# A change to a kernel

A Trainium2 kernel in raw Bass. Each change is traced through the code before it is run; then its result is given, and at the end why.

## The inputs

From the reference program:

~~~python
kernel_name = 'mk_xattn_ffn_d1_seqx_r2_69ca5d'
~~~

The reference program's inputs, by name, type and shape:

~~~text
x: float32 [1, 4096, 512]
ctx_768: float32 [1, 3202, 384]
mask_BxS_bf1: bool [1, 4096]
mask_BxS2_bf1: bool [1, 3202]
L0_xattn_Wq: float32 [512, 128]
L0_xattn_Wk: float32 [384, 128]
L0_xattn_Wv: float32 [384, 512]
L0_xattn_W_film_in: float32 [512, 1024]
L0_xattn_b_film_in: float32 [1024]
L0_xattn_W_film_out: float32 [512, 1024]
L0_xattn_b_film_out: float32 [1024]
L0_xattn_g_norm_in: float32 [512]
L0_xattn_b_norm_in: float32 [512]
L0_xattn_g_norm_out: float32 [512]
L0_xattn_b_norm_out: float32 [512]
L0_xattn_g_ffn: float32 [512]
L0_xattn_b_ffn: float32 [512]
L0_xattn_W1: float32 [512, 2048]
L0_xattn_b1: float32 [2048]
L0_xattn_W2: float32 [2048, 512]
L0_xattn_b2: float32 [512]
L0_xattn_log_dt: float32 [512]
L0_xattn_A_re: float32 [512, 64]
L0_xattn_A_im: float32 [512, 64]
L0_xattn_C_re: float32 [512, 64]
L0_xattn_C_im: float32 [512, 64]
L0_xattn_D_skip: float32 [512]
L0_xattn_mod_gate: float32 []
L0_ffn_w1: float32 [2048, 512]
L0_ffn_conv_w: float32 [2048, 1, 3]
L0_ffn_conv_b: float32 [2048]
L0_ffn_w2: float32 [512, 2048]
~~~

## The kernel

This version passes the check below. Parts that the changes do not touch are left out, as marked.

~~~python
import math
from contextlib import ExitStack
import numpy as np
import concourse.bass as bass
from concourse import mybir
F32 = mybir.dt.float32
BF16 = mybir.dt.bfloat16
F32R = mybir.dt.float32r
I32 = mybir.dt.int32
U8 = mybir.dt.uint8
ALU = mybir.AluOpType
ACT = mybir.ActivationFunctionType
AX = mybir.AxisListType
P = 128
T, D = 4096, 512
G, DV = 3202, 384
H, DH = 4, 32
# ... lines 18 to 20 left out
NS = 64
TILES = T // P
GC = -(-G // P)
GLAST = G - (GC - 1) * P
DC = D // P
# ... lines 26 to 39 left out
    def sb(name, shape, dt=F32):
        return scope.enter_context(nc.sbuf_tensor(name, shape, dt))
# ... lines 42 to 54 left out
        last = nc.vector.bn_aggr(mv[:, k, :], stats[:, k, :])
# ... lines 56 to 60 left out
        last = nc.vector.tensor_scalar(out[:, k, :], x[:, k, :], mv[:, k, 0:1], rstd[:, k:k + 1],
                                       ALU.subtract, ALU.mult)
    return last
def key_rows(h):
    at = h % 2 * 2 * DH
    return slice(at, at + DH), slice(at + DH, at + 2 * DH), slice(h * DH, (h + 1) * DH)
def prepare_attention(nc, sem, const, a, KT, dram):
    scope, sb, ps = phase_scope(nc)
    ident, eps = const["ident"], const["eps"]
# ... lines 70 to 72 left out
    with scope:
# ... lines 74 to 93 left out
        with nc.Block() as block:
# ... lines 95 to 111 left out
            def _(pool):
# ... lines 113 to 119 left out
                def store_queries(m, b):
                    q = 2 * m + b
                    pool.wait_ge(s["q_copied"], q + 2)
                    pool.dma_start(dram["qt"][:, :, bass.ts(q, QUAD * P)].rearrange("c p t -> p c t"), qt[:, b].bitcast(F32)).then_inc(s["q_stored"], 16)
# ... lines 124 to 177 left out
            def _(act):
# ... lines 179 to 181 left out
                def copy_x(q):
                    act.wait_ge(s["xt_turned"], q + 1)
                    nc.scalar.activation(xtT[:], tp[:], ACT.Copy).then_inc(s["xtT_ready"], 1)
# ... lines 185 to 189 left out
                for q in range(cquads + 1):
                    w = QUAD * P if q < cquads else P + GLAST
                    act.wait_ge(s["cx_turned"], q + 3)
                    nc.scalar.activation(cxT[:, :, 0:w], tp[:, 0:VC, 0:w], ACT.Copy).then_inc(s["cxT_ready"], 1)
                    act.wait_ge(s["k_done"], q + 1)
                    for h in range(H):
                        high, _, src = key_rows(h)
                        last = nc.scalar.activation(KT[high, h // 2, q * BANK:q * BANK + w], kp[src, 0:w], ACT.Copy)
                    last.then_inc(s["k_high"], 1)
            @block.tensor
            def _(pe):
                pe.sem_inc(s["cx_turned"], 2)
                pe.wait_ge(s["weights_in"], 32)
                with pe.Fori(0, quads // 2) as i:
                    for b in range(2):
                        q = 2 * i + b
                        pe.wait_ge(s["xt_ready"], q + 1)
                        for c in range(DC):
                            for k in range(QUAD):
                                last = nc.tensor.transpose(tp[:, c, k * P:(k + 1) * P], xt[:, b, k, c * P:(c + 1) * P],
                                                           ident[:])
# ... lines 211 to 217 left out
                for q in range(cquads + 1):
# ... lines 219 to 221 left out
                    for c in range(VC):
                        for k, n in parts:
                            last = nc.tensor.transpose(tp[:, c, k * P:k * P + n], cx[0:n, q % 2, k, c * P:(c + 1) * P],
                                                       ident[0:n, 0:n])
# ... lines 226 to 233 left out
def attention(nc, sem, const, a, KT, dram):
    scope, sb, ps = phase_scope(nc)
    ident, ones = const["ident"], const["ones"]
    with scope:
# ... lines 238 to 282 left out
        with nc.Block() as block:
            @block.sync
            def _(sp):
                qd = dram["qt"].rearrange("c (p e d) t -> e d c p t", e=2, d=DH)
                def load_queries(n):
                    for e in range(2):
                        for r in range(2):
                            at = (2 * e + r) * DH
                            sp.dma_start(q[at:at + DH].bitcast(F32), qd[e, :, :, :, bass.ts(n, P)]).then_inc(s["q_in"], 16)
                sp.dma_start(mask8, a["mask2"].partition_broadcast(P)).then_inc(s["mask_in"], 16)
                load_queries(0)
                sp.dma_start(tmask8[:], a["mask1"].rearrange("(n p) -> p n", p=P), allow_slow_non_contiguous=True).then_inc(s["mask_in"], 16)
# ... lines 295 to 322 left out
            def _(dve):
# ... lines 324 to 358 left out
                def thresholds(b, heads):
# ... lines 360 to 368 left out
                    at = slice(heads[0], heads[-1] + 1)
                    least = tops[:, b, at, TOP - 1]
                    nc.vector.tensor_scalar(margin[:, at], least, -1.0 - 2.0 ** -23, 2.0 ** -80, ALU.mult, ALU.add)
                    dve.drain()
                    nc.vector.scalar_tensor_tensor(below[:, at], least, -1.0 + 2.0 ** -23, margin[:, at], ALU.mult, ALU.max).then_inc(s["below_ready"], 1)
# ... lines 374 to 386 left out
                def turn(n, b, first=False):
                    segments(n, b, 1)
                    segments(n, b, 2)
                    if not first:
                        check(n - 1, 1 - b)
                    segments(n, b, 3)
                    if not first:
# ... lines 394 to 396 left out
                    if not first:
                        keep_top(n - 1, 1 - b, 2)
                    segments(n, b, 0)
                    if not first:
# ... lines 401 to 403 left out
                turn(0, 0, first=True)
# ... lines 405 to 414 left out
            def _(act):
# ... lines 416 to 423 left out
                def copy_scores(n, b, h, groups=range(HALVES)):
                    for k in groups:
                        act.wait_ge(s["score_done"], GROUPS * n + HALVES * ORDER.index(h) + k + 1)
                        w = min(2 * BANK, G - 2 * BANK * k)
                        nc.scalar.activation(S[:, b, h, 2 * BANK * k:2 * BANK * k + w],
                                             score[k % 2][:, :, :].rearrange("p c k -> p (c k)")[:, 0:w],
                                             ACT.Copy).then_inc(s["score_copied"], 1)
# ... lines 431 to 451 left out
                def copy_turned(n, b, g):
# ... lines 453 to 456 left out
                    if g < TURNS - 1:
                        nc.scalar.activation(attnT[:, e], tp[e][:], ACT.Copy).then_inc(s["turn_copied"], 1)
                    else:
                        nc.scalar.activation(attnT[:, e, 0:w - 1, :], tp[e][:, 0:w - 1, :], ACT.Copy)
                        nc.scalar.activation(attnT[0:GLAST, e, w - 1, :], tp[e][0:GLAST, w - 1, :], ACT.Copy).then_inc(s["turn_copied"], 1)
                def copy_context(n):
# ... lines 463 to 466 left out
                    nc.scalar.activation(u[:], up[:, 0:DV], ACT.Copy, scale=tmask[:, bass.ds(n, 1)]).then_inc(s["u_copied"], 1)
                    act.wait_ge(s["u_copied"], n + 2)
                    act.sem_inc(s["passed"], 1)
                    act.dma_start(dram["u"][bass.ts(n, P), :], u[:]).then_inc(s["u_stored"], 16)
# ... lines 471 to 538 left out
            def _(pe):
                pe.sem_inc(s["times_done"], 2)
                pe.wait_ge(s["expected_set"], 1)
                def scores(n, h, groups=range(HALVES), freed=None):
                    at = slice(h % 2 * 2 * DH, (h % 2 + 1) * 2 * DH)
                    if h == ORDER[0]:
                        pe.wait_ge(s["q_in"], 16 * 4 * (n + 1))
                    for k in groups:
# ... lines 547 to 549 left out
                        for j in range(2 * k, chunks_in(k)):
                            w = chunk(j).stop - chunk(j).start
                            for part in range(2):
                                last = nc.tensor.matmul(score[k % 2][:, j % 2, 0:w], lhsT=q[at, part, h // 2, :],
                                                        rhs=KT[at, h // 2, chunk(j)], start=(part == 0), stop=(part == 1))
# ... lines 555 to 559 left out
                def turn_attention(n, b, g):
# ... lines 561 to 563 left out
                    for c in range(4 * g, min(4 * g + 4, GC)):
                        w = P if c < GC - 1 else GLAST
                        last = nc.tensor.transpose(tp[e][0:w, c - 4 * g, :], S[:, b, 0, c * P:c * P + w], ident[:])
# ... lines 567 to 630 left out
def modulate(nc, sem, const, a, wf, fb, X, dram):
    scope, sb, ps = phase_scope(nc)
    with scope:
# ... lines 634 to 642 left out
        offset = sb("mod_offset", [P, D])
# ... lines 644 to 656 left out
        with nc.Block() as block:
            @block.sync
            def _(sp):
                sp.dma_start(gain[:], a["g_norm_in"].partition_broadcast(P)).then_inc(s["rows_in"], 16)
                sp.dma_start(offset[:], a["b_norm_in"].partition_broadcast(P)).then_inc(s["rows_in"], 16)
                with sp.Fori(0, TILES // 2) as i:
                    for b in range(2):
                        n = 2 * i + b
                        sp.wait_ge(s["xt_read"], n + 1)
                        sp.dma_start(xt[:, b], dram["xt"][bass.ts(n, P), :]).then_inc(s[f"in{b}"], 16)
                        sp.wait_ge(s["u_turned"], n + 1)
                        sp.dma_start(u[:, b], dram["u"][bass.ts(n, P), :]).then_inc(s[f"in{b}"], 16)
            @block.gpsimd
            def _(pool):
# ... lines 671 to 675 left out
                def affine(m, b):
# ... lines 677 to 679 left out
                    nc.gpsimd.tensor_tensor(xn[:, b], xn[:, b], offset[:], ALU.add).then_inc(s["affine"], 1)
# ... lines 681 to 735 left out
            def _(act):
                act.sem_inc(s["X_ready"], 2)
                def root(m, b):
                    act.wait_ge(s["std_wanted"], 2 * m + b + 1)
                    nc.scalar.activation(rstd[:], mv[:, 1:2], ACT.Sqrt, bias=const["eps"][:, 0:1]).then_inc(s["std_ready"], 1)
                def copy_u(m, b):
                    act.wait_ge(s["u_turned"], 2 * m + b + 3)
                    nc.scalar.activation(uT[:, b, 0], tp[b][:], ACT.Copy).then_inc(s["uT_high"], 1)
                def high_x(m, b):
# ... lines 745 to 748 left out
                    nc.scalar.activation(xm_parts[:, b, 0], xm[:, b], ACT.Copy).then_inc(s["xm_high"], 1)
                def copy_x(m, b):
# ... lines 751 to 753 left out
                    nc.scalar.activation(x_by_channel[:, :, bass.ds(n, 1)], rp[b][:].unsqueeze(2), ACT.Copy).then_inc(s["X_ready"], 1)
# ... lines 755 to 769 left out
            def _(pe):
                pe.sem_inc(s["u_turned"], 2)
                pe.sem_inc(s["reversed"], 2)
                def turn_u(m, b):
                    pe.wait_ge(s[f"in{b}"], 32 * (m + 1))
                    for c in range(VC):
                        last = nc.tensor.transpose(tp[b][:, c, :], u[:, b, c * P:(c + 1) * P], const["ident"][:])
# ... lines 777 to 815 left out
CHUNKS = TILES
PART = 32
POWERS = 4
KROW = 2 * P
def layer_weights(nc, sem, const, a, W, root, wf, fb, X, mean, dram):
    scope, sb, ps = phase_scope(nc)
# ... lines 822 to 824 left out
    with scope:
# ... lines 826 to 837 left out
        offset = sb("lw_offset", [P, DC])
# ... lines 839 to 863 left out
        with nc.Block() as block:
            @block.sync
            def _(sp):
# ... lines 867 to 880 left out
                sp.dma_start(offset[:], a["b_ffn"].rearrange("(c p) -> p c", p=P), allow_slow_non_contiguous=True).then_inc(s["bias_in"], 16)
# ... lines 882 to 926 left out
            def _(pe):
                pe.wait_ge(s["in"], 16 * 5)
                pe.wait_ge(s["row_set"], 1)
                for e in range(2):
                    at = slice(NS * e, NS * (e + 1))
                    for j in range(4):
                        for c in range(DC):
                            nc.tensor.matmul(pin[at, j // 2, j % 2, NS * c:NS * (c + 1)], lhsT=raw[:, j, c, :],
                                             rhs=const["ident"][:, e::2], start=True, stop=True)
                    last = nc.tensor.matmul(pin[at, 2, 0, :], lhsT=one_row[:], rhs=ldt[0:1, e::2],
# ... lines 937 to 939 left out
                for c in range(VC):
                    for k in range(DC):
                        last = nc.tensor.transpose(tp[:, c, k * P:(k + 1) * P], wv[:, c, k * P:(k + 1) * P], const["ident"][:])
# ... lines 943 to 956 left out
                for k in range(SLICES):
# ... lines 958 to 962 left out
                    for c in range(DC):
                        last = nc.tensor.matmul(bank, lhsT=offset[:, c:c + 1], rhs=w1[:, k % 2, c, :], start=False, stop=(c == DC - 1))
# ... lines 965 to 974 left out
                for i in range(2 * FC):
# ... lines 976 to 982 left out
                    for c in range(DC):
                        block_at = next_w1[:, f, c * P:(c + 1) * P] if j == 0 else next_w2[:, c, f * P:(f + 1) * P]
                        last = nc.tensor.transpose(turned_bank(i)[:, c * P:(c + 1) * P], block_at, const["ident"][:])
                    last.then_inc(s["next_turned"], 1)
            @block.scalar
            def _(act):
                act.wait_ge(s["spread"], 1)
                for j in range(5):
                    last = nc.scalar.activation(sc[:, j], pin[:, j // 2, j % 2, :], ACT.Copy)
                last.then_inc(s["sc_ready"], 1)
                act.wait_ge(s["turned"], 1)
                for c in range(VC):
                    last = nc.scalar.activation(wvT[:, :, c * P:(c + 1) * P], tp[:, c, :].rearrange("p (k q) -> p k q", q=P), ACT.Copy)
                last.then_inc(s["turn_copied"], 1)
                act.wait_ge(s["wv_in"], 32)
                def copy(side):
                    for j, (c, half) in enumerate(products):
                        act.wait_ge(s["multiplied"], len(products) * side + j + 1)
                        nc.scalar.activation(wf[:, c, half * D:(half + 1) * D], mp[j % 2][:], ACT.Copy,
# ... lines 1002 to 1008 left out
                for k in range(SLICES):
                    act.wait_ge(s["biased"], k + 1)
                    nc.scalar.activation(bias[:, k * BANK:(k + 1) * BANK], tp[0:1, k % VC, :], ACT.Copy).then_inc(s["bias_copied"], 1)
# ... lines 1012 to 1133 left out
                     v.tensor_tensor(t[5][:], t[4][:], t[0][:], ALU.mult), v.scalar_tensor_tensor(t[3][:], t[4][:], 1.0, t[3][:], ALU.subtract, ALU.mult))
                then(v.scalar_tensor_tensor(t[1][:], t[4][:], 1.0, t[1][:], ALU.subtract, ALU.mult))
                then(v.tensor_tensor(root[:, 0], t[2][:], t[1][:], ALU.subtract), v.tensor_tensor(root[:, 1], t[5][:], t[3][:], ALU.subtract))
                for k in range(PIECES):
                    v.tensor_scalar(piece(1, k), piece(1, k), inverse[:, 1:2], ROUND, ALU.mult, ALU.add)
                dve.drain()
                for k in range(PIECES):
                    v.tensor_scalar(piece(1, k), piece(1, k), ROUND - 1.0, ROUND + 1.0, ALU.max, ALU.min).then_inc(s["next_rounded1"], 1)
                for f in range(FC):
                    dve.wait_ge(s["next_turned"], FC + f + 1)
                    if f % 4 == 0 and f >= 8:
                        dve.wait_ge(s[f"next_stored1{f // 4 % 2}"], 16)
                        dve.sem_inc(s["passed"], 1)
                    v.tensor_scalar(turned_w2[:, f // 4 % 2, f % 4, :], turned_bank(FC + f), ROUND, None, ALU.subtract).then_inc(s["next_copied1"], 1)
                dve.wait_ge(s["next_copied1"], FC)
def s4d(nc, sem, const, a, W, root, X, dram):
    scope, sb, ps = phase_scope(nc)
    GP = PART // 2
    PARTS = D // PART
    RING = 4
    PIECE = 16
    SIDE = P // CHUNKS
    OUT = 4 * SIDE
    LOADS = 4
    AHEAD = 4
    UP = 2 * SIDE
    ROWS = GP // SIDE
    HALF = CHUNKS // 2
    BLOCK = POWERS
    BLOCKS = CHUNKS // BLOCK
    BOTH = 2 * GP
    with scope:
        Q = sb("s4_Q", [P, RING, 2, GP, P + 1])
        S = sb("s4_S", [P, 2, 2, CHUNKS + 1, BOTH])
        QT = sb("s4_QT", [P, 2, 4, P])
        M = sb("s4_M", [P, 2, 2, 2, GP, PIECE])
        R = M.rearrange("p a b c k w -> p (a b c k w)")
        powers = sb("s4_powers", [P, POWERS - 1, 2, PAIRS])
        turn = sb("s4_turn", [P, BLOCK, 2, 2, BOTH])
        hankel = sb("s4_hankel", [P, LOADS, SIDE, P])
        yT = sb("s4_yT", [P, 4, P])
        UT = yT.rearrange("p (h a) n -> p h a n", a=2)
        y = sb("s4_y", [P, CHUNKS, 2 * PART])
        Kz = sb("s4_Kz", [P, 2, ROWS, CHUNKS * SIDE + 1])
        Krow = sb("s4_Krow", [P, KROW])
        skip = sb("s4_skip", [P, PARTS])
        tp = [ps(f"s4_tp{k}", [P, 4, P]) for k in range(2)]
        utp = ps("s4_utp", [P, 2, 2, P])
        stp = ps("s4_stp", [P, 2, 2, P])
        ytp = [ps(f"s4_ytp{k}", [P, 4, P]) for k in range(2)]
        yp = ps("s4_yp", [P, OUT, CHUNKS])
        ksp = ps("s4_ksp", [P, P])
        x_by_channel = X[:].rearrange("p c d -> p (c d)").rearrange("p (d c) -> p d c", c=CHUNKS)
        s = {n: sem("s4_" + n) for n in (
            "skip_in", "row_set", "Kz_ready", "Q_ready", "turned", "QT_ready", "U_done", "UT_ready", "U_turned", "U_copied", "powers_made", "turn_ready",
            "K_done", "K_row", "K_stored", "h_in0", "h_in1", "h_in2", "h_in3", "h_used", "S_ready", "y_done", "yT_ready", "y_turned",
            "y_copied", "y_stored")}
        YG = PART // OUT
        HG = PART // SIDE
        TG = GP // 2
        UG = GP // UP
        def pairs(g):
            return slice(GP * g, GP * (g + 1))
        def both(G):
            return slice(BOTH * G, BOTH * (G + 1))
        with nc.Block() as block:
            @block.sync
            def _(sp):
                sp.wait_ge(s["row_set"], 1)
                by_row = a["D_skip"].rearrange("(g r x) -> x r g", r=ROWS, x=2 * SIDE)
                for j in range(SIDE):
                    for e in range(2):
                        at = CHUNKS * j + HALF * e
                        sp.dma_start(skip[at:at + ROWS, :], by_row[2 * j + e], allow_slow_non_contiguous=True).then_inc(s["skip_in"], 16)
                y_by_row = dram["y"].rearrange("(n p) d -> p n d", p=P)
                def load(g, j):
# ... lines 1210 to 1217 stand in the diff
                    if g >= 0:
                        sp.wait_ge(s["K_stored"], 16 * (g + 1))
                        for j in range(AHEAD):
                            load(g, j)
                        if g % 2 == 0 and g:
                            sp.wait_ge(s["y_copied"], YG * g)
                            sp.dma_start(y_by_row[:, :, PART * (g - 2):PART * g], y[:]).then_inc(s["y_stored"], 16)
                    if i < PARTS:
                        sp.wait_ge(s["K_row"], i + 1)
                        sp.dma_start(dram["K"][i, :, :], Krow[:]).then_inc(s["K_stored"], 16)
                    if g >= 0:
                        for j in range(AHEAD, HG):
                            load(g, j)
                sp.wait_ge(s["y_copied"], YG * PARTS)
                sp.dma_start(y_by_row[:, :, PART * (PARTS - 2):PART * PARTS], y[:]).then_inc(s["y_stored"], 16)
                sp.wait_ge(s["y_stored"], 16 * PARTS // 2)
            @block.gpsimd
            def _(pool):
                nc.gpsimd.memset(skip[:], 0.0).then_inc(s["row_set"], 1)
                nc.gpsimd.memset(Krow[:], 0.0)
                nc.gpsimd.memset(S[:, :, :, 0, :], 0.0)
                nc.gpsimd.memset(Kz[:], 0.0).then_inc(s["row_set"], 1)
                def kernel_weights(g):
                    pool.drain()
                    if g:
                        pool.wait_ge(s["K_done"], g)
                    for part in range(2):
                        for e in range(2):
                            at = slice(NS * e, NS * (e + 1))
                            last = nc.gpsimd.tensor_scalar(Kz[at, part, :, HALF * e:HALF * e + CHUNKS * (SIDE - 1) + 1:CHUNKS],
                                                           root[at, part, pairs(g)].rearrange("p (r j) -> p r j", j=SIDE),
                                                           -1.0 if part else 1.0, None, ALU.mult)
                    last.then_inc(s["Kz_ready"], 1)
                    pool.drain()
                def chunk_turn(G):
                    if G:
                        pool.wait_ge(s["S_ready"], G)
                    for to, source in ((turn[:, 0:1], W[:, LEVELS:]), (turn[:, 1:], powers)):
                        for part in range(2):
                            nc.gpsimd.tensor_copy(to[:, :, part, part], source[:, :, 0, both(G)])
                        nc.gpsimd.tensor_copy(to[:, :, 1, 0], source[:, :, 1, both(G)])
                        last = nc.gpsimd.tensor_scalar(to[:, :, 0, 1], source[:, :, 1, both(G)], -1.0, None, ALU.mult)
                    last.then_inc(s["turn_ready"], 1)
                pool.drain()
                kernel_weights(0)
                once = W[:, LEVELS]
                for left, right, out in ((once, once, powers[:, 0]), (powers[:, 0], once, powers[:, 1]), (powers[:, 0], powers[:, 0], powers[:, 2])):
                    for part in range(2):
                        nc.gpsimd.tensor_tensor(S[:, 0, part, 1:1 + PAIRS // BOTH, :].rearrange("p c n -> p (c n)"), left[:, part], right[:, part], ALU.mult)
                        nc.gpsimd.tensor_tensor(S[:, 1, part, 1:1 + PAIRS // BOTH, :].rearrange("p c n -> p (c n)"), left[:, part], right[:, 1 - part], ALU.mult)
                    pool.drain()
                    for part, op in ((0, ALU.subtract), (1, ALU.add)):
                        last = nc.gpsimd.tensor_tensor(out[:, part].rearrange("p (c n) -> p c n", n=BOTH), S[:, part, 0, 1:1 + PAIRS // BOTH, :],
                                                       S[:, part, 1, 1:1 + PAIRS // BOTH, :], op)
# ... lines 1272 to 1281 stand in the diff
                def table(g):
                    b = g % RING
                    at = pairs(g)
                    def products(level, first, w, slot):
                        for part in range(2):
                            v.tensor_tensor(M[:, slot, part, :, :, 0:w], Q[:, b, :, :, first:first + w],
                                            W[:, level, part, at].unsqueeze(1).unsqueeze(3).broadcast_to([P, 2, GP, w]), ALU.mult)
                    def sums(to, w, slot):
                        v.tensor_tensor(Q[:, b, 0, :, to:to + w], M[:, slot, 0, 0, :, 0:w], M[:, slot, 1, 1, :, 0:w], ALU.subtract)
                        return v.tensor_tensor(Q[:, b, 1, :, to:to + w], M[:, slot, 0, 1, :, 0:w], M[:, slot, 1, 0, :, 0:w], ALU.add)
                    dve.drain()
                    if g >= RING:
                        dve.wait_ge(s["y_done"], YG * (g - RING + 1))
                    v.tensor_copy(Q[:, b, :, :, 0], root[:, :, at])
                    dve.drain()
                    products(LEVELS, 0, 1, 1)
                    products(0, 0, 1, 0)
                    dve.drain()
                    sums(P, 1, 1)
                    sums(1, 1, 0)
                    for level in range(1, LEVELS):
                        n = 1 << level
                        for first in range(0, n, 2 * PIECE):
                            dve.drain()
                            for slot in range(min(2, -(-n // PIECE))):
                                products(level, first + slot * PIECE, min(n, PIECE), slot)
                            dve.drain()
                            for slot in range(min(2, -(-n // PIECE))):
                                last = sums(n + first + slot * PIECE, min(n, PIECE), slot)
                    last.then_inc(s["Q_ready"], 1)
                def carry(G):
                    blocks = S[:, G % 2, :, 0:CHUNKS, :].rearrange("p s (b j) n -> p s b j n", j=BLOCK)
                    def products(to, power, source, count):
                        for part in range(2):
                            v.tensor_tensor(to[:, part], source[:, part].unsqueeze(1).broadcast_to([P, 2, count, BOTH]),
                                            turn[:, power - 1, part].unsqueeze(2).broadcast_to([P, 2, count, BOTH]), ALU.mult)
                    def room(slot, count):
                        at = slot * 2 * 2 * BLOCKS * BOTH
                        return R[:, at:at + 4 * count * BOTH].rearrange("p (s o b n) -> p s o b n", s=2, o=2, n=BOTH)
# ... lines 1321 to 1367 left out
            def _(act):
                act.wait_ge(s["skip_in"], 16 * 2 * SIDE)
                act.wait_ge(s["row_set"], 2)
                act.wait_ge(s["powers_made"], 1)
                def copy_gathered(g, k):
                    act.wait_ge(s["U_done"], UG * g + k + 1)
                    nc.scalar.activation(UT, utp[:], ACT.Copy).then_inc(s["UT_ready"], 1)
                def copy_states(g, k):
                    act.wait_ge(s["U_turned"], UG * g + k + 1)
                    first = GP * (g % 2) + UP * k
                    for part in range(2):
                        last = nc.scalar.activation(S[:, g // 2 % 2, part, 1:CHUNKS + 1, first:first + UP].rearrange("p c (q k) -> p q k c", k=SIDE),
                                                    stp[:, :, part].rearrange("p q (k c) -> p q k c", k=SIDE), ACT.Copy,
                                                    scale=-1.0 if part else 1.0)
                    last.then_inc(s["U_copied"], 1)
                def gather(g):
                    for j in range(TG):
                        act.wait_ge(s["turned"], TG * g + j + 1)
                        nc.scalar.activation(QT[:, j % 2], tp[j % 2][:], ACT.Copy).then_inc(s["QT_ready"], 1)
                        if j % 4 == 1 and j > 4:
                            copy_gathered(g, j // 4 - 1)
                        if j % 4 == 3 and j > 4:
                            copy_states(g, j // 4 - 1)
                    copy_gathered(g, UG - 1)
                    act.wait_ge(s["K_done"], g + 1)
                    if g:
                        act.wait_ge(s["K_stored"], 16 * g)
                    nc.scalar.activation(Krow[:, P:KROW - 1], ksp[:, 1:P], ACT.Copy)
                    nc.scalar.activation(Krow[:, P - 1:P], ksp[:, 0:1], ACT.Identity, bias=skip[:, g:g + 1]).then_inc(s["K_row"], 1)
                    copy_states(g, UG - 1)
                def spread(g):
                    for j in range(YG + 1):
                        if j < YG:
                            act.wait_ge(s["y_done"], YG * g + j + 1)
                            if YG * g + j:
                                act.wait_ge(s["y_turned"], YG * g + j)
                            nc.scalar.activation(yT[:], ytp[j % 2][:], ACT.Copy).then_inc(s["yT_ready"], 1)
                        if j:
# ... lines 1406 to 1413 stand in the diff
                    gather(g + 2)
                    spread(g)
                spread(PARTS - 2)
                spread(PARTS - 1)
                act.wait_ge(s["y_copied"], YG * PARTS)
            @block.tensor
            def _(pe):
                def gather(g):
                    b = g % RING
                    pe.wait_ge(s["Q_ready"], g + 1)
                    def turn_tables(j):
                        if TG * g + j >= 2:
                            pe.wait_ge(s["QT_ready"], TG * g + j - 1)
                        for k in range(2):
                            for part in range(2):
                                last = nc.tensor.transpose(tp[j % 2][:, 2 * k + part, :], Q[:, b, part, 2 * j + k, 1:P + 1], const["ident"][:])
                        last.then_inc(s["turned"], 1)
                    def sum_kernel(j):
                        if j == 0:
                            pe.wait_ge(s["Kz_ready"], g + 1)
                            if g:
                                pe.wait_ge(s["K_row"], g)
                        for part in range(2):
                            for k in range(2):
                                pair = 2 * j + k
                                at = CHUNKS * (pair % SIDE)
                                last = nc.tensor.matmul(ksp[at:at + CHUNKS, :], lhsT=Kz[:, part].rearrange("p r x -> p (r x)")[:, CHUNKS * pair:CHUNKS * (pair + 1)],
                                                        rhs=Q[:, b, part, pair, 0:P], start=(j < SIDE // 2 and part == 0),
                                                        stop=(j >= TG - SIDE // 2 and part == 1))
                        if j == TG - 1:
                            last.then_inc(s["K_done"], 1)
                    def turn_states(k):
# ... lines 1446 to 1448 left out
                        for h in range(2):
                            for part in range(2):
                                last = nc.tensor.transpose(stp[:, h, part, :], UT[:, h, part, :], const["ident"][:])
                        last.then_inc(s["U_turned"], 1)
                    turn_tables(0)
                    for j in range(TG):
                        if j < TG - 1:
                            turn_tables(j + 1)
                        sum_kernel(j)
                        pe.wait_ge(s["QT_ready"], TG * g + j + 1)
                        if j % 4 == 0 and UG * g + j // 4:
                            pe.wait_ge(s["UT_ready"], UG * g + j // 4)
                        for e in range(2):
                            for k in range(2):
                                pair = 2 * j + k
                                at = CHUNKS * (pair % SIDE)
                                last = nc.tensor.matmul(utp[at:at + CHUNKS, pair // SIDE % 2, :, NS * e:NS * (e + 1)],
                                                        lhsT=x_by_channel[:, PART * g + 2 * pair + e, :],
                                                        rhs=QT[:, j % 2, 2 * k:2 * k + 2, NS * e:NS * (e + 1)],
                                                        start=True, stop=True)
                        if j % 4 == 3:
                            last.then_inc(s["U_done"], 1)
                        if j % 4 == 2 and j > 4:
                            turn_states(j // 4 - 1)
                    turn_states(UG - 1)
                def spread(g):
                    b = g % RING
                    pe.wait_ge(s["S_ready"], g // 2 + 1)
                    def products(j):
                        if YG * g + j >= 2:
# ... lines 1479 to 1485 stand in the diff
                                                        rhs=hankel[:, load % LOADS, k, :], start=True, stop=False)
                            last.then_inc(s["h_used"], 1)
                            for part in range(2):
                                for k, d in enumerate(channels):
                                    at = slice(NS * (d % 2), NS * (d % 2 + 1))
                                    last = nc.tensor.matmul(ytp[j % 2][CHUNKS * k:CHUNKS * (k + 1), q, :],
                                                            lhsT=S[at, g // 2 % 2, part, 0:CHUNKS, GP * (g % 2) + d // 2],
                                                            rhs=Q[at, b, part, d // 2, 0:P], start=False, stop=(part == 1))
                        last.then_inc(s["y_done"], 1)
                    def turn_back(j):
                        pe.wait_ge(s["yT_ready"], YG * g + j + 1)
                        if YG * g + j:
                            pe.wait_ge(s["y_copied"], YG * g + j)
                        for q in range(OUT // SIDE):
                            last = nc.tensor.transpose(yp[:, SIDE * q:SIDE * (q + 1), :].rearrange("p d c -> p (d c)"), yT[:, q, :], const["ident"][:])
                        last.then_inc(s["y_turned"], 1)
                    products(0)
                    for j in range(YG):
                        if j + 1 < YG:
                            products(j + 1)
                        turn_back(j)
                gather(0)
                gather(1)
                for g in range(PARTS - 2):
                    gather(g + 2)
                    spread(g)
                spread(PARTS - 2)
                spread(PARTS - 1)
LEAST = 1e-5
LEVEL = 127.0
def feed_forward(nc, sem, const, a, qstep, dram):
    scope, sb, ps = phase_scope(nc)
    QUADS = TILES // QUAD
    FC = HID // P
    TURN_U, FILM, READ_FILM, TURN_Q = (1, 4, 7, 10), (2, 5, 8, 11), (3, 6, 9, 12), (12, 13, 14, 15)
    TERMS = ((0, 0), (0, 1), (1, 0))
    RING = 3
    with scope:
        W1 = sb("ff_W1", [P, DC, HID], F32R)
        W2 = sb("ff_W2", [P, FC, D], F32R)
        w1_low = sb("ff_w1_low", [P, RING, DC, P], F32R)
        w2_low = sb("ff_w2_low", [P, RING, D], F32R)
# ... lines 1528 to 1531 left out
        rows = {n: sb("ff_" + n, [P, D]) for n in ("b2", "g_norm_out", "b_norm_out")}
# ... lines 1533 to 1566 left out
        with nc.Block() as block:
            @block.sync
            def _(sp):
# ... lines 1570 to 1631 left out
                for n in rows:
                    sp.dma_start(rows[n][:], a[n].partition_broadcast(P)).then_inc(s["rows_in"], 16)
# ... lines 1634 to 1665 left out
            def _(pool):
                nc.gpsimd.memset(zero[:], 0.0).then_inc(s["edges"], 1)
                pool.wait_ge(s["film_in"], 32)
                def front(g, k):
                    n = QUAD * g + k
                    at = xt[:, g % RING, k]
# ... lines 1672 to 1675 left out
                    nc.gpsimd.tensor_tensor(at, at, fb[:, D:2 * D], ALU.add)
                    pool.drain()
                    nc.gpsimd.tensor_tensor(at, at, sc[:], ALU.add).then_inc(s["modulated"], 1)
                def bias(g):
                    for k in range(QUAD):
                        pool.wait_ge(s["h_ready"], QUAD * g + k + 1)
                        last = nc.gpsimd.tensor_tensor(xt[:, g % RING, k], xt[:, g % RING, k], rows["b2"][:], ALU.add)
                    last.then_inc(s["biased"], 1)
                def back(g):
                    pool.wait_ge(s["x_in"], 16 * (g + 1))
                    nc.gpsimd.tensor_tensor(x[:], x[:], rows["b_norm_out"][:].unsqueeze(1).broadcast_to([P, QUAD, D]), ALU.add)
                    for k in range(QUAD):
                        at = xt[:, g % RING, k]
                        pool.wait_ge(s["out_normed"], QUAD * g + k + 1)
                        nc.gpsimd.tensor_tensor(at, at, rows["g_norm_out"][:], ALU.mult)
                        pool.drain()
                        nc.gpsimd.tensor_tensor(x[:, k], x[:, k], at, ALU.add).then_inc(s["x_ready"], 1)
# ... lines 1693 to 1871 left out
            def _(act):
                act.dma_start(gain[:], a["g_ffn"].rearrange("(c p) -> p c", p=P), allow_slow_non_contiguous=True).then_inc(s["small_in"], 16)
                act.dma_start(b1[:], dram["b1"].rearrange("(f p) -> p f", p=P), allow_slow_non_contiguous=True).then_inc(s["small_in"], 16)
                act.wait_ge(s["edges"], 1)
                act.dma_start(dram["qT"][:, :, 0], zero[:], allow_slow_non_contiguous=True).then_inc(s["qT_stored"], 16)
                act.dma_start(dram["qT"][:, :, T + 1], zero[:], allow_slow_non_contiguous=True).then_inc(s["qT_stored"], 16)
                def root(name, ready, g):
                    act.wait_ge(s[name + "_wanted"], g + 1)
                    nc.scalar.activation(rstd[name][:], mv[name][:, :, 1], ACT.Sqrt, bias=const["eps"][:, 0:1]).then_inc(s[ready], 1)
                def copy_u(g, k):
                    act.wait_ge(s["u_turned"], QUAD * g + k + 1)
                    nc.scalar.activation(uT[:, 0], fl[0][:, 0:DV].rearrange("p (c t) -> p c t", t=P), ACT.Copy).then_inc(s["uT_high"], 1)
                def copy_h(g, k):
                    act.wait_ge(s["h_turned"], QUAD * g + k + 1)
                    nc.scalar.activation(hT[:, 0, :, k * P:(k + 1) * P], fl[k % 2][:].rearrange("p (c t) -> p c t", t=P), ACT.Copy).then_inc(s["hT_high"], 1)
                def copy_q(g, k):
# ... lines 1888 to 1890 left out
                    nc.scalar.activation(qT[:, :, k * P:(k + 1) * P], fl[1][:].bitcast(BF16)[:, 0:D].rearrange("p (c t) -> p c t", t=P),
                                         ACT.Copy).then_inc(s["qT_ready"], 1)
# ... lines 1893 to 1895 left out
                def high1(f):
                    act.wait_ge(s[f"raw1_in{f % 2}"], 16 * (f // 2 + 1))
                    for c in range(DC):
                        last = nc.scalar.activation(W1[:, c, f * P:(f + 1) * P], raw1[f % 2][:, c, :], ACT.Copy, scale=gain[:, c:c + 1])
                    last.then_inc(s["high1"], 1)
                def high2(f):
                    act.wait_ge(s[f"raw2_in{f % 2}"], 16 * (f // 2 + 1))
                    nc.scalar.activation(W2[:, f, :], raw2[f % 2], ACT.Copy).then_inc(s["high2"], 1)
                def turn(g):
                    for f in range(FC):
                        F = FC * g + f
# ... lines 1907 to 1946 left out
            def _(pe):
                def turn_u(g, k):
# ... lines 1949 to 1954 left out
                    for c in range(VC):
                        last = nc.tensor.transpose(fl[0][:, c * P:(c + 1) * P], u[:, k, c * P:(c + 1) * P], const["ident"][:])
# ... lines 1957 to 1968 left out
                def turn_h(g, k):
# ... lines 1970 to 1975 left out
                    for c in range(DC):
                        last = nc.tensor.transpose(fl[k % 2][:, c * P:(c + 1) * P], h[:, k % 2, c * P:(c + 1) * P], const["ident"][:])
                    last.then_inc(s["h_turned"], 1)
                def turn_q(g, k):
# ... lines 1980 to 1985 left out
                    for c in range(DC):
                        last = nc.tensor.transpose(fl[1][:].bitcast(BF16)[:, c * P:(c + 1) * P], q[:, k, c * P:(c + 1) * P],
                                                   const["ident_bf"][:])
                    last.then_inc(s["q_turned"], 1)
                def first(F):
# ... lines 1991 to 2019 left out
                def turn(g):
                    for f in range(FC):
                        F = FC * g + f
                        first(F)
# ... lines 2024 to 2052 left out
def row_steps(nc, sem, const, W1q, W2q, mean, qstep, rowstep, dram):
    scope, sb, ps = phase_scope(nc)
    with scope:
# ... lines 2056 to 2059 left out
        with nc.Block() as block:
# ... lines 2061 to 2066 left out
            def _(dve):
# ... lines 2068 to 2070 left out
                for q in range(TILES // QUAD):
                    if q >= 2:
                        dve.wait_ge(s["spread"], q - 1)
                    for k in range(QUAD):
                        n = QUAD * q + k
                        last = nc.vector.tensor_scalar(diag[:, q % 2, k, :], const["ident"][:], qstep[:, n:n + 1], None, ALU.mult)
# ... lines 2077 to 2086 left out
            def _(act):
                for q in range(TILES // QUAD):
                    act.wait_ge(s["spread"], q + 1)
                    nc.scalar.activation(rowstep[:, 1 + q * BANK:1 + (q + 1) * BANK], rp[q % 2][:], ACT.Copy,
                                         scale=mean[:, 0:1]).then_inc(s["rows_copied"], 1)
                act.wait_ge(s["rows_copied"], TILES // QUAD)
def bit_feed_forward(nc, sem, const, a, W1q, W2q, mean, rowstep, dram, out):
    scope, sb, ps = phase_scope(nc)
    FC = HID // P
    BT = 2 * P
    BLOCKS = T // BT
# ... lines 2098 to 2100 left out
    with scope:
# ... lines 2102 to 2129 left out
        with nc.Block() as block:
            @block.sync
            def _(sp):
                sp.dma_start(taps[:], a["conv_w"].rearrange("(f p) o k -> p f (o k)", p=P), allow_slow_non_contiguous=True).then_inc(s["taps_in"], 16)
                sp.dma_start(tap_bias[:], a["conv_b"].rearrange("(f p) -> p f", p=P), allow_slow_non_contiguous=True).then_inc(s["taps_in"], 16)
                def load(m, b):
# ... lines 2136 to 2138 left out
                    sp.dma_start(qin[:, b], dram["qT"][:, :, bass.ds(BT * n, HALO)]).then_inc(s[f"q_in{b}"], 16)
# ... lines 2140 to 2150 left out
                load(0, 0)
                load(0, 1)
                load_x(0, 0)
                load_x(0, 1)
                load(1, 0)
                load(1, 1)
                with sp.Fori(0, half - 2) as i:
                    for b in range(2):
                        load(i + 2, b)
# ... lines 2160 to 2203 left out
            def _(dve):
                dve.sem_inc(s["y_ready"], 2)
                dve.sem_inc(s["dequantised"], 2)
                def dequantise(m, b, j):
# ... lines 2208 to 2212 left out
                    nc.vector.tensor_tensor(hidden[:, j % DEEP], hp[j % 2][:, :, 0:HALO],
                                            rowstep[:, bass.ds(BT * n, HALO)].unsqueeze(1).broadcast_to([P, 2, HALO]),
# ... lines 2215 to 2230 left out
                def steps(m, b):
# ... lines 2232 to 2242 left out
                    for k in range(2):
                        last = nc.vector.tensor_scalar(diag[:, k], const["ident"][:], step[:, k:k + 1], None, ALU.mult)
# ... lines 2245 to 2297 left out
            def _(act):
# ... lines 2299 to 2302 left out
                def first_taps(m, b, j):
# ... lines 2304 to 2311 left out
                    for k in range(1, 3):
                        last = nc.scalar.activation(others[:, j % 2, k - 1], hidden[:, j % DEEP, 1, k:k + BT], ACT.Copy, scale=taps[:, 2 * j + 1, k:k + 1])
# ... lines 2314 to 2322 left out
                def copy_scale(m, b):
                    act.wait_ge(s["steps_spread"], 2 * m + b + 1)
                    nc.scalar.activation(scale[:, b], sp_[:, 0:BT], ACT.Copy).then_inc(s["scale_ready"], 1)
                def turn(m, b, first=False):
                    first_taps(m, b, 0)
                    for j in range(JC):
# ... lines 2329 to 2331 left out
                        if not first and j == 6:
                            copy_scale(*before(m, b))
                act.sem_inc(s["quantised"], 2 * JC)
                turn(0, 0, first=True)
# ... lines 2336 to 2341 left out
            def _(pe):
                pe.sem_inc(s["block_done"], 2)
                pe.wait_ge(s["every_set"], 1)
                def first(m, b, j):
# ... lines 2346 to 2355 left out
                def turn_top(m, b):
                    pe.wait_ge(s["top_done"], 2 * (2 * m + b) + 2)
                    for t in range(2):
                        last = nc.tensor.transpose(mp[:, t, :], top[:, t * P:(t + 1) * P], const["ident"][:])
# ... lines 2360 to 2375 left out
                def turn(m, b, ends=3):
                    for j in range(JC):
                        first(m, b, j)
# ... lines 2379 to 2397 left out
def xattn_ffn(nc, a, out):
    whole = ExitStack()
    with whole:
# ... lines 2401 to 2408 left out
        def sb(name, shape, dt=F32):
            return whole.enter_context(nc.sbuf_tensor(name, shape, dt))
        dram = {
            "xt": nc.dram_tensor("scratch_xt", (T, D), F32).ap(),
            "qt": nc.dram_tensor("scratch_qt", (2, P, T), F32).ap(),
            "u": nc.dram_tensor("scratch_u", (T, DV), F32).ap(),
            "x2": nc.dram_tensor("scratch_x2", (T, D), F32).ap(),
            "qT": nc.dram_tensor("scratch_qT", (P, DC, T + 2), BF16).ap(),
            "wf": nc.dram_tensor("scratch_wf", (P, VC, 2 * D), F32).ap(),
            "fb": nc.dram_tensor("scratch_fb", (P, 2 * D), F32).ap(),
            "b1": nc.dram_tensor("scratch_b1", (HID,), F32).ap(),
            "K": nc.dram_tensor("scratch_K", (D // PART, P, KROW), F32).ap(),
            "y": nc.dram_tensor("scratch_y", (T, D), F32).ap(),
            "w1l": nc.dram_tensor("scratch_w1l", (HID // P, P, D), F32).ap(),
            "w2l": nc.dram_tensor("scratch_w2l", (HID // P, P, D), F32).ap(),
            "w1q": nc.dram_tensor("scratch_w1q", (P, DC, HID), BF16).ap(),
            "w2q": nc.dram_tensor("scratch_w2q", (P, HID // P, D), BF16).ap(),
        }
        const = {"ident": sb("ident", [P, P]), "ones": sb("ones", [P, 1]),
# ... lines 2428 to 2430 left out
        with nc.Block() as block:
            @block.gpsimd
            def _(pool):
                nc.gpsimd.memset(const["ident"][:], 0.0)
                nc.gpsimd.memset(const["ones"][:], 1.0)
                nc.gpsimd.memset(const["eps"][:], EPS)
                pool.drain()
                nc.gpsimd.affine_select(out=const["ident"][:], in_=const["ident"][:], compare_op=ALU.not_equal, fill=1.0,
                                        base=0, pattern=[[-1, P]], channel_multiplier=1).then_inc(ident_made, 1)
                pool.wait_ge(ident_made, 1)
                nc.gpsimd.tensor_copy(const["ident_bf"][:], const["ident"][:]).then_inc(ident_made, 1)
# ... lines 2442 to 2445 left out
        with keys:
            KT = keys.enter_context(nc.sbuf_tensor("KT", [P, H // 2, G], F32R))
            prepare_attention(nc, sem, const, a, KT, dram)
            end_phase()
            attention(nc, sem, const, a, KT, dram)
            end_phase()
        rows = ExitStack()
        with rows:
            X = rows.enter_context(nc.sbuf_tensor("X", [P, TILES, D], F32))
            layer = ExitStack()
            with layer:
# ... lines 2457 to 2459 left out
                with film:
                    wf = film.enter_context(nc.sbuf_tensor("wf_in", [P, VC, 2 * D], F32))
                    fb = film.enter_context(nc.sbuf_tensor("fb_in", [P, 2 * D], F32))
                    layer_weights(nc, sem, const, a, W, root, wf, fb, X, mean, dram)
                    end_phase()
                    modulate(nc, sem, const, a, wf, fb, X, dram)
                    end_phase()
                s4d(nc, sem, const, a, W, root, X, dram)
                end_phase()
        feed_forward(nc, sem, const, a, qstep, dram)
        end_phase()
        third = ExitStack()
        with third:
# ... lines 2473 to 2475 left out
            row_steps(nc, sem, const, W1q, W2q, mean, qstep, rowstep, dram)
            end_phase()
            bit_feed_forward(nc, sem, const, a, W1q, W2q, mean, rowstep, dram, out)
# ... lines 2479 to 2499 left out
~~~

## The check

Each version is built for the chip and then run in the instruction-level simulator with its race detector on. The run must end, and the outputs must be finite and agree with the reference within bounds. A version can fail by a data race, a semaphore race, a deadlock, NaN or inf, wrong values, a read of memory that it has not written, or a refusal by the build. The simulator fills memory that was never written with NaN and refuses most reads of bytes that still belong to an earlier tile.

## Change 1, to the kernel above

~~~diff
--- before.py
+++ after.py
@@ -1210,8 +1210,8 @@
                     before = HG * g + j - LOADS
                     if before >= 0:
                         sp.wait_ge(s["h_used"], before + 1)
-                    first = dram["K"][g, CHUNKS * 2 * (j % 2) + j // 2:CHUNKS * 2 * (j % 2) + j // 2 + 1, :]
-                    skewed = bass.AP(tensor=first.tensor, offset=first.offset, ap=[[1, P], [HALF * KROW, SIDE], [1, P]])
+                    rows = dram["K"][g, HALF * j:HALF * j + ROWS, :]
+                    skewed = bass.AP(tensor=rows.tensor, offset=rows.offset, ap=[[1, P], [KROW, SIDE], [1, P]])
                     sp.dma_start(hankel[:, j % LOADS], skewed).then_inc(s[f"h_in{j % LOADS}"], 16)
                 for i in range(PARTS + 2):
                     g = i - 2
@@ -1272,10 +1272,10 @@
                     pool.drain()
                 last.then_inc(s["powers_made"], 1)
                 for g in range(PARTS):
-                    if g % 2 == 0:
-                        chunk_turn(g // 2)
                     if g:
                         kernel_weights(g)
+                    if g % 2:
+                        chunk_turn(g // 2)
             @block.vector
             def _(dve):
                 v = nc.vector
@@ -1406,8 +1406,10 @@
                             act.wait_ge(s["y_turned"], YG * g + j)
                             if g % 2 == 0 and j == 1 and g:
                                 act.wait_ge(s["y_stored"], 16 * (g // 2))
-                            first = PART * (g % 2) + OUT * (j - 1)
-                            nc.scalar.activation(y[:, :, first:first + OUT], yp[:].rearrange("p d c -> p c d"), ACT.Copy).then_inc(s["y_copied"], 1)
+                            to = y[:, :, PART * (g % 2):PART * (g % 2 + 1)].rearrange("p c (k x) -> p c k x", k=SIDE)
+                            loads = OUT // SIDE
+                            nc.scalar.activation(to[:, :, :, loads * (j - 1):loads * j], yp[:].rearrange("p (q k) c -> p c k q", k=SIDE),
+                                                 ACT.Copy).then_inc(s["y_copied"], 1)
                 gather(0)
                 gather(1)
                 for g in range(PARTS - 2):
@@ -1479,7 +1481,7 @@
                             pe.wait_ge(s["yT_ready"], YG * g + j - 1)
                         for q in range(OUT // SIDE):
                             load = j * (OUT // SIDE) + q
-                            channels = [OUT * j + SIDE * q + k for k in range(SIDE)]
+                            channels = [2 * SIDE * k + load for k in range(SIDE)]
                             pe.wait_ge(s[f"h_in{load % LOADS}"], 16 * (HG // LOADS * g + load // LOADS + 1))
                             for k, d in enumerate(channels):
                                 last = nc.tensor.matmul(ytp[j % 2][CHUNKS * k:CHUNKS * (k + 1), q, :], lhsT=x_by_channel[:, PART * g + d, :],
~~~

### Trace

1. The hunks in order.
   - `load(g, j)`: the DRAM start row and row step of the Hankel read into `hankel[:, j % LOADS]`; semaphore `h_in*` unchanged.
   - GpSimd loop: `kernel_weights(g)` now comes before `chunk_turn(g // 2)`, which moves from even g to odd g. Touches `Kz`, `turn`, `K_done`, `S_ready`, `Kz_ready`, `turn_ready`.
   - ScalarE `spread`: the copy from `yp` to `y` gets new access patterns; `y_copied` unchanged.
   - TensorE `products`: the channel list changes, which indexes `x_by_channel`, `S`, `Q` and their partition halves.

2. Constants: CHUNKS 32, PART 32, GP 16, PARTS 16, SIDE 4, OUT 16, ROWS 4, HALF 16, KROW 256, YG 2, HG 8, TG 8, LOADS 4, BOTH 32.

3. Which channel lies in which row of `dram["K"][g]`? `Kz[at, part, :, HALF * e : ... : CHUNKS]` puts pair 4r+j at row r, column 16e+32j. A row has 129 elements, so the flat place is 129r+16e+32j. The lhsT slice for pair 4r+j starts at 128r+32j, so the non-zero column inside it is r+16e. The output goes to `ksp[at:at + CHUNKS]` with at = 32j. Row 32j+16e+r of `Krow` is therefore channel 2(4r+j)+e = 8r+(2j+e). In short, row 16x+r holds channel 8r+x. The skip load agrees: `"(g r x) -> x r g"` with x=8 puts `by_row[2 * j + e]` at 32j+16e.

4. Does the new load fetch what the new channel list names? Load j starts at row 16j and steps one row of KROW four times: rows 16j+k, channels 8k+j. The list is `2 * SIDE * k + load` = 8k+load.
   - Load 0: rows 0 to 3, channels 0, 8, 16, 24.
   - Load 5: rows 80 to 83, channels 5, 13, 21, 29.
   - Load 7: rows 112 to 115, channels 7, 15, 23, 31.

   The eight loads cover 0 to 31 once. The old form gave 4j+k through the same map, which confirms the row map. Only `rows.tensor` and `rows.offset` are used, and ROWS equals SIDE.

5. Bounds and written bytes: the source index in a row is p+t, at most 254, under 256. `Krow` columns 0 to 126 come from the memset, 127 and 128 to 254 from ScalarE. The store writes all 128 rows of K[g], and `sp.wait_ge(s["K_stored"], 16 * (g + 1))` precedes the loads. Repeated source elements are allowed for a DMA. The destination is [128, 4, 128] on both sides. Slot reuse still waits on `h_used`, one increment per load. Nothing is stale here.

6. TensorE operands. For d=8k+load, d%2 is load%2 and d//2 is 4k+load//2, at most 15 (load 7, k 3). `x_by_channel[:, PART * g + d, :]` reaches 511 at g=15. The states half `NS * (d % 2)` and pair d//2 match the place where `gather` put them: `lhsT=x_by_channel[:, PART * g + 2 * pair + e]` into columns `NS * e`, which the transpose makes partitions. `Q[at, b, part, d // 2]` follows the same parity.

7. Do the row tile and column tile combinations cause trouble? Previously k=0,2 used rows 0 and k=1,3 used rows 64; now an entire load uses one half. Output starts are 0, 32, 64, 96, operand starts 0 or 64, both legal positions. Different row tiles writing one bank × quadrant is the collision case in the Trainium skill's PSUM page. Within a load all k and both parts now share the row tile, so there is less mixing than before. Between loads, full 128-row Hankel matmuls stand between the two halves, as before.

8. Accumulation flags: the Hankel matmul with `start=True` clears the bank in quadrant k, then two parts add. The next q starts only after the previous q's groups in all quadrants ended, so clearing bits destroys no open sum. The four Hankel starts hit four distinct quadrants. Closed.

9. Does the copy-out return channels to their columns? `ytp` partition 32k+c, slot q, becomes through the transpose `yp[t, 4q + k, c]`. The source view `"p (q k) c -> p c k q"` with k=4 reads index 4q+k. The destination view `"p c (k x) -> p c k x"` gives column 8k+x, with x from 4(j-1) to 4j. For step j-1 the load is 4(j-1)+q, so the channel 8k+4(j-1)+q goes to that column. Both shapes are [128, 32, 4, 4], a partition plus three free dims, the rank `copy_states` also uses. The output is fp32 in SBUF, the input PSUM: legal for ScalarE. Steps j=1 and j=2 write x 0..3 and 4..7, all 32 columns of the half.

10. Are y's hazards still covered? Each step now touches columns spread over its half of 32, never the other half. The wait `y_stored >= 16 * (g // 2)` at even g, j==1 precedes every write of a new pair. The store waits `y_copied >= YG * g` for the complete earlier pair. A partial step is never stored.

11. GpSimd order, first trips: kw(1), ct(0), kw(2), kw(3), ct(1), kw(4). At the end: kw(14), kw(15), ct(7). `turn_ready` still reaches 8 and `Kz_ready` 16.

12. Could the later `chunk_turn` close a cycle? ct(0) now needs `K_done >= 1`, which gather(0) gives with only Q_ready 1 and Kz_ready 1. carry(0) works on the states of g=0 and g=1, so it comes after gather(1) anyway. ct(1) follows kw(3), which needs `K_done >= 3`: gather(2), which comes before spread(0) on TensorE and needs kw(2) only. ct(1) also waits `S_ready >= 1`, carry(0), already possible. kw(4) then waits gather(3), which comes after spread(0), fed by S_ready 1. In general ct(G) needs gather(2G) and carry(G-1), while carry(G) needs the states of gather(2G+1). Last: ct(7) needs gather(14) and S_ready 7, and spread(14) follows gather(15). No cycle in the printed lines. The VectorE call order and its `turn_ready` wait are left out; a wait even before table(2G+1) would still be met.

13. Is any ordering lost on `turn`, `powers` or `Kz`? `turn` is overwritten only after `S_ready >= G`, the same wait as before. `powers` was written and drained before the loop. kw drains at both ends, so ct's neighbours are separated. `Kz` depends on `K_done`, whose wait travels with the function. Removing the earlier S_ready wait before kw(2) does not expose `Kz`: its only reader is `sum_kernel`.

14. The riskiest new access is the strided copy `to[:, :, :, loads * (j - 1):loads * j]`, which has to invert the new channel map; step 9's identity 8k+4(j-1)+q closes it. The GpSimd reorder relaxes a stall and step 12 finds no cycle. The residual doubt is the hidden VectorE body. The forecast is a pass.

Verdict before the run: it passes the check (chance of passing: 93 in 100).

### Result

The version failed with a data race.

~~~text
PsumBankConflict: PSUM bank conflict (core 0): PE WRITE(s4_ytp0) and the earlier PE WRITE(s4_ytp0) both use PSUM bank 4, partitions 0-31, and nothing orders them: the earlier instruction is PE instruction #5086 and engine PE is only synchronized with PE instructions through #5073. PSUM collision: two Tensor Engine matmuls from different row tiles (stationary operands at SBUF partitions 0 and 64, tiling mode 64x32) write the same PSUM bank quadrant (partitions 0-31 and 0-31) without ordering. The PE array runs different row tiles of one tiling mode concurrently; on trn2 this is NRT error 1004 (PSUM_COLLISION) at 4 or more fp32 columns per matmul and silently wrong sums at 1-2 columns.
Prior Instruction I-11188 :  PE Matmult out=[dt.float32@s4_ytp0_set:[[512, 32], [1, 128]]] in=[dt.float32@s4_Q_set+2064:[[16512, 64], [1, 128]], dt.float32@s4_S_set+1056:[[4224, 64], [32, 32]]] start_tensor_calc=False stop_tensor_calc=True tile_size=(64, 32) tile_position=(0, 0) 
Current Instruction I-11197 :  PE Matmult out=[dt.float32@s4_ytp0_set+128:[[512, 32], [1, 128]]] in=[dt.float32@s4_Q_set+1056768:[[16512, 64], [1, 128]], dt.float32@s4_S_set+270336:[[4224, 64], [32, 32]]] start_tensor_calc=False stop_tensor_calc=False tile_size=(64, 32) tile_position=(64, 0) 
~~~

## Trying a fix

Both writes are TensorE matmuls into `s4_ytp0`, bank 4, partitions 0-31, so k=0. I-11188 writes offset 0 (q=0, part 1) from stationary partition 0; I-11197 writes offset 128 (q=1, part 0) from partition 64. PE is synchronized only through #5073, before #5086. The old list gave `d % 2` = k % 2, one row tile per quadrant. The changed line `channels = [2 * SIDE * k + load ...]` gives `load % 2`, which flips at each q in the same bank. Step 7 counted row tiles within a load, missed this, and took the Hankel matmuls for ordering. A repair must give each bank × quadrant one row tile. Letting step j take channels 8k+2q+j keeps the consecutive-row loads and needs no wait; load and copy-out must follow.

~~~diff
--- before.py
+++ after.py
@@ -1211,5 +1211,6 @@
                     if before >= 0:
                         sp.wait_ge(s["h_used"], before + 1)
-                    rows = dram["K"][g, HALF * j:HALF * j + ROWS, :]
+                    x = YG * (j % (HG // YG)) + j // (HG // YG)
+                    rows = dram["K"][g, HALF * x:HALF * x + ROWS, :]
                     skewed = bass.AP(tensor=rows.tensor, offset=rows.offset, ap=[[1, P], [KROW, SIDE], [1, P]])
                     sp.dma_start(hankel[:, j % LOADS], skewed).then_inc(s[f"h_in{j % LOADS}"], 16)
@@ -1408,6 +1409,5 @@
                                 act.wait_ge(s["y_stored"], 16 * (g // 2))
                             to = y[:, :, PART * (g % 2):PART * (g % 2 + 1)].rearrange("p c (k x) -> p c k x", k=SIDE)
-                            loads = OUT // SIDE
-                            nc.scalar.activation(to[:, :, :, loads * (j - 1):loads * j], yp[:].rearrange("p (q k) c -> p c k q", k=SIDE),
+                            nc.scalar.activation(to[:, :, :, j - 1::YG], yp[:].rearrange("p (q k) c -> p c k q", k=SIDE),
                                                  ACT.Copy).then_inc(s["y_copied"], 1)
                 gather(0)
@@ -1482,5 +1482,5 @@
                         for q in range(OUT // SIDE):
                             load = j * (OUT // SIDE) + q
-                            channels = [2 * SIDE * k + load for k in range(SIDE)]
+                            channels = [2 * SIDE * k + YG * q + j for k in range(SIDE)]
                             pe.wait_ge(s[f"h_in{load % LOADS}"], 16 * (HG // LOADS * g + load // LOADS + 1))
                             for k, d in enumerate(channels):
~~~

With YG 2, `d % 2` equals j, so `ytp[0]` always takes row tile 0 and `ytp[1]` row tile 64, in every g. Loads 0 to 7 fetch x = 0, 2, 4, 6, 1, 3, 5, 7, matching channels 8k+2q+j, and the copy-out writes x = j-1, j+1, j+3, j+5, four values for four q. Semaphore counts stay. The risks are the stepped destination pattern and a fault in the GpSimd reorder that the first message hid; both look small. Chance of passing: 92 in 100.

The patched version passed the check.

The run confirms that the channel order, the load order and the stepped copy-out agree; the patched version was not run on a chip. The patch cures the fault, since each bank keeps one row half. The consecutive-row loads stay, though no longer in row order. The GpSimd reorder passed only together with the rest. "A repair must give each bank × quadrant one row tile" is too strong: a semaphore wait between the two matmuls would also order them.

## Why change 1 failed

The rule is in the message and in the Trainium skill's PSUM page: different row tiles of one tiling mode in one bank × quadrant collide unless software orders them. What protected these lines before was the list `OUT * j + SIDE * q + k`, whose parity is that of k. Whether the full-height matmuls in between would separate the two on a chip was not run, so harm there is unclear.

The trace in hindsight. Step 7 went wrong. It named the right rule, then closed with "less mixing than before" and "full 128-row Hankel matmuls stand between the two halves, as before". Neither clause was checked per quadrant. In the earlier list, d = 16j + 4q + k, the mixing was across quadrants, which the rule allows. Nothing stood "between the two halves" of a quadrant, because a quadrant had only one.

The step took issue order for separation, while the skill's PSUM page leaves it to software to synchronize different row tiles. Writing d%2 beside k for loads 0 and 1, old and new, would have shown the change from the printed lines. Step 14 then ranked the strided copy as the riskiest access and left the residual doubt to the hidden VectorE body, so the row tiles were not looked at again. Steps 3, 4 and 9, on the channel map and the copy-out, hold on recount.

To carry over. When a change permutes which operand half feeds a partition-sliced matmul, tabulate row tile against output quadrant over successive matmuls into the same bank. Do not count an intervening full-height matmul as ordering between two row tiles.
